# A change to a kernel

A Trainium2 kernel in raw Bass. Each change is traced through the code before it is run; then its result is given, and at the end why.

## The kernel

This version passes the check below. Parts that the changes do not touch are left out, as marked.

~~~python
from contextlib import ExitStack
import concourse.bass as bass
from concourse import mybir
ALU = mybir.AluOpType
ACT = mybir.ActivationFunctionType
F32 = mybir.dt.float32
BF16 = mybir.dt.bfloat16
U32 = mybir.dt.uint32
I32 = mybir.dt.int32
AX_X = mybir.AxisListType.X
P = 128
PATCH = 16
N = 196
HALF = N // 2
D = 128
H = 8
HD = D // H
NE = 8
HID = 256
EPS = 1e-5
RING = 4
LAST_LAG = 8
W2_FROM = 12
CH = 128
NPAIR = NE * (NE - 1) // 2
TO, W_LO, W_HI, XW = 2 * D, 2 * D + 1, 2 * D + 2, 2 * D + 4
HR = 8
XR = 10
WR = 6
WW = 2 * HID + 4
QUAD = 4
JUNK_ROW = float(1 << 20)
NUMBER = float(NE * NE)
STRIP = 32
ROW_BIAS, ROW_MAX, ROW_END = HD, HD + 1, HD + 2
PAIRS = H // 2
T_ORDER = (1, 0, 3, 2)
ROWS, PROJ, TURNED, S1, S2, PV = 0, 1, 2, 3, 5, 7
XBANKS, HBANKS, YBANKS = (0, 2), (3, 4, 5), (6, 7, 1)
class Image:
    def __init__(self, slot, it, lag, count):
        c = slot - lag
        self.ring = c % RING
        self.turn = it + c // RING
        self.ring2, self.turn2 = c % 2, RING // 2 * it + c // 2
        self.n = RING * it + c
        self.live = not isinstance(self.n, int) or 0 <= self.n < count
def wait(eng, sem, value):
    if not isinstance(value, int) or value > 0:
        eng.wait_ge(sem, value)
def freed(eng, *users):
    for img, sem, value in users:
        if img.live:
            wait(eng, sem, value)
            return
def strip(h):
    return h // QUAD, slice(STRIP * (h % QUAD), STRIP * (h % QUAD) + ROW_END)
def vit_block(nc, x, wtok, wqkv, wo, gw1, gw2, wexp, w2, b2, cols, rows, edges, attr, ebw, consts, tri,
              tokens, out):
    NB = x.shape[0]
    NK = x.shape[2]
    NT = NB * N
    TILES = 2 * NB
    SPAN = NT + CH
    SPANS = NPAIR // 2
    NCH = (NT + NPAIR * (CH - 1)) // CH
    EJ = edges.shape[2]
    assert NCH <= P
    with ExitStack() as ctx:
        def sb(name, shape, dt=F32):
            return ctx.enter_context(nc.sbuf_tensor(name, shape, dt))
        def sem(name):
            return ctx.enter_context(nc.semaphore(name))
        ps = ctx.enter_context(nc.psum_tensor("ps", [P, 8, 512], F32))
        xsort = nc.dram_tensor("xsort", ((SPANS + 1) * SPAN, XW), F32, kind="Internal").ap()
        wtok_s = sb("wtok_s", [P, NK, D])
        wqkv_s = sb("wqkv_s", [P, 5, D])
        wo_s = sb("wo_s", [P, D])
        gw1_s = sb("gw1_s", [P, D])
        gw2_s = sb("gw2_s", [P, NE])
        cols_s = sb("cols_s", [P, 6])
        vb_s = sb("vb_s", [HALF, 2, D])
        gb2_s = sb("gb2_s", [HALF, 2, NE])
# ... lines 84 to 89 left out
        plan_in = sb("plan_in", [P, 1 + 2 * NPAIR])
        chunk_row = plan_in[:, 0:1]
        row_steps = plan_in[:, 1:].rearrange("p (a e) -> p a e", a=2)
        lower = sb("lower", [HALF, 2, P], BF16)
        w2_s = sb("w2_s", [P, NPAIR, 2 * HID])
        b2_s = sb("b2_s", [P, NPAIR, 2 * D])
        room1 = sb("room1", [P, max(WR * WW, H * 2 * N)])
        edge_i = room1[:, 0:2 * EJ].bitcast(I32).rearrange("p (a j) -> p a j", a=2)
        edge_f = room1[:, 2 * EJ:4 * EJ].rearrange("p (a j) -> p a j", a=2)
# ... lines 99 to 139 left out
        shift2 = sb("shift2", [HALF, 2])
        room3 = sb("room3", [P, max(RING * 2, XR) * XW])
        xs = room3[0:HALF, 0:RING * 2 * XW].rearrange("p (r c w) -> p r c w", r=RING, c=2)
        xs_cols = sb("xs_cols", [P, N])
# ... lines 144 to 163 left out
        plan = sb("plan", [P, 5, NPAIR])
        limit = sb("limit", [P, NPAIR + 1])
        count_i = sb("count_i", [P, NPAIR], I32)
        chunk = sb("chunk", [P, 8])
        plan_i = sb("plan_i", [1, 2, P], I32)
        filler = sb("filler", [P, XW])
        one_col = sb("one_col", [1, 8])
        xg = room3[:, 0:XR * XW].rearrange("p (r w) -> p r w", r=XR)
        wring = room1[:, 0:WR * WW].rearrange("p (r w) -> p r w", r=WR)
        xg_cols = room2[:, 0:3 * CH].rearrange("p (r n) -> p r n", r=3)
        hid = room2[:, 3 * CH:15 * CH].rearrange("p (r j n) -> p r j n", r=3, j=4)
        ys = patches[:].rearrange("p r k n -> p (r k n)")[:, 0:XR * D].rearrange("p (r d) -> p r d", r=XR)
        c_embed, c_qkv, c_edge, c_misc = sem("c_embed"), sem("c_qkv"), sem("c_edge"), sem("c_misc")
        x_loaded = [sem(f"x_loaded{r}") for r in range(2)]
# ... lines 178 to 181 left out
        embed_done, hrows_done, xncols_done = sem("embed_done"), sem("hrows_done"), sem("xncols_done")
        q_done, k_done, v_done, s1_done, s2_done, pv_done = (
            sem(x) for x in ("q_done", "k_done", "v_done", "s1_done", "s2_done", "pv_done"))
        max_T, sums_T, att_T, o_done, xs_T, gate1_done, gate2_done, rank_done = (
            sem(x) for x in ("max_T", "sums_T", "att_T", "o_done", "xs_T", "gate1_done", "gate2_done", "rank_done"))
# ... lines 187 to 194 left out
            sem(x) for x in ("h2_ready", "stats2_ready", "mv2_ready", "rstd2_ready", "xs_ready"))
        logits_ready, top_ready, top_i_ready, top_f_ready, code_ready, hot_ready = (
            sem(x) for x in ("logits_ready", "top_ready", "top_i_ready", "top_f_ready", "code_ready", "hot_ready"))
        sign_ready, turned_ready, gate_d8_ready, gate_e_ready, gate_step, gate_d_ready, odds_ready, odds_step = (
            sem(x) for x in ("sign_ready", "turned_ready", "gate_d8_ready", "gate_e_ready", "gate_step",
                             "gate_d_ready", "odds_ready", "odds_step"))
        pos_mid = sem("pos_mid")
        w_ready, one_ready = sem("w_ready"), sem("one_ready")
        place_ready, base_mid, base_ready, pos_f_ready, pos_ready = (
            sem(x) for x in ("place_ready", "base_mid", "base_ready", "pos_f_ready", "pos_ready"))
        var_ready, var2_ready, ob_added = sem("var_ready"), sem("var2_ready"), sem("ob_added")
        shift_ready, shift2_ready = sem("shift_ready"), sem("shift2_ready")
        to_ready, tokens_in, steps_in = sem("to_ready"), sem("tokens_in"), sem("steps_in")
        plan_step, chunk_ready, chunk_T, plan_ready, filled = (
            sem(x) for x in ("plan_step", "chunk_ready", "chunk_T", "plan_ready", "filled"))
        w2_in = sem("w2_in")
        xg_loaded = [sem(f"xg_loaded{r}") for r in range(XR)]
        w_loaded = [sem(f"w_loaded{r}") for r in range(WR)]
        y_sent = [sem(f"y_sent{r}") for r in range(XR)]
        y_mid = sem("y_mid")
        xg_T, xg_ready, hid_done, hid_ready, y_done, y_ready = (
            sem(x) for x in ("xg_T", "xg_ready", "hid_done", "hid_ready", "y_done", "y_ready"))
        block = ctx.enter_context(nc.Block())
        def apart(eng, it):
            if not isinstance(it, int):
                eng.sem_inc(gone_on, 1)
        def slots(eng, slot):
            for t in range(NB + LAST_LAG):
                slot(t, 0)
        def place_of(c):
            return 2 * c if 2 * c < NCH else 2 * (c - (NCH + 1) // 2) + 1
        def chunks(one):
            for c in range(NCH):
                one(c)
        def tile_rows(n):
            return h_ring[:, n % HR]
        @block.sync
        def _(sp):
            sp.dma_start(wtok_s[:], wtok).then_inc(c_embed, 16)
            sp.dma_start(cols_s[:], cols).then_inc(c_embed, 16)
            sp.dma_start(patches[:, 0], x[0]).then_inc(x_loaded[0], 16)
            sp.dma_start(ident[:], consts[:, 0:P]).then_inc(c_embed, 16)
            sp.dma_start(wqkv_s[:], wqkv).then_inc(c_qkv, 16)
            sp.dma_start(vb_s[:], rows[0:1, 0:2 * D].to_broadcast([HALF, 2 * D]).rearrange(
                "p (c d) -> p c d", c=2)).then_inc(c_qkv, 16)
            sp.dma_start(wo_s[:], wo).then_inc(c_misc, 16)
# ... lines 241 to 251 left out
            def slot(t, it):
                a = Image(t, it, -1, NB)
                if a.live:
                    wait(sp, embed_done, a.n - 1)
                    apart(sp, it)
                    sp.dma_start(patches[:, a.ring2], x[bass.ds(a.n, 1)].rearrange("o p k n -> p (o k) n")).then_inc(
                        x_loaded[a.ring2], 16)
                if t == 1:
                    sp.wait_ge(memsets, 4)
                    spans = xsort.rearrange("(m r) w -> r m w", r=SPAN)
                    one = filler[:].rearrange("p (o w) -> p o w", o=1)
                    sp.dma_start(spans[0:CH], one.to_broadcast([P, SPANS + 1, XW])).then_inc(filled, 16)
                    sp.dma_start(spans[SPAN - CH:SPAN, 0:SPANS], one.to_broadcast([P, SPANS, XW])).then_inc(filled, 16)
                pair = t - W2_FROM
                if 0 <= pair < NPAIR:
                    sp.dma_start(w2_s[:, pair], w2[pair]).then_inc(w2_in, 16)
                    sp.dma_start(b2_s[:, pair], b2[pair:pair + 1, :].to_broadcast([P, 2 * D])).then_inc(w2_in, 16)
            slots(sp, slot)
            sp.wait_ge(plan_ready, 1)
            for r in range(RING):
                sp.wait_ge(rows_sent[r], 32 * len(range(r, NB, RING)))
            def load(c):
                ring, turn = c % XR, c // XR
                row = sp.value_load(plan_i[0:1, 0, place_of(c):place_of(c) + 1], min_val=0, max_val=SPANS * SPAN)
                wait(sp, y_sent[ring], 16 * turn)
                sp.dma_start(xg[:, ring], xsort[bass.ds(row, CH), :]).then_inc(xg_loaded[ring], 16)
            chunks(load)
            for r in range(XR):
                sp.wait_ge(y_sent[r], 16 * len(range(r, NCH, XR)))
        @block.gpsimd
        def _(pool):
            nc.gpsimd.memset(eb_wide[:], 0.0).then_inc(memsets, 1)
            nc.gpsimd.memset(xs[:, :, :, 2 * D:XW], 0.0).then_inc(memsets, 1)
            nc.gpsimd.memset(filler[:], 0.0).then_inc(memsets, 1)
            pool.wait_ge(memsets, 3)
            nc.gpsimd.memset(filler[:, TO:TO + 1].bitcast(U32), int(JUNK_ROW)).then_inc(memsets, 1)
            nc.gpsimd.memset(rowmax[:], 0.0).then_inc(memsets, 1)
            nc.gpsimd.memset(vaug[:, :, :, :, HD:2 * HD], 1.0).then_inc(memsets, 1)
            nc.gpsimd.memset(power[:], -0.5).then_inc(memsets, 1)
            nc.gpsimd.memset(limit[:], 0.0).then_inc(memsets, 1)
            nc.gpsimd.memset(one_col[:], 0.0).then_inc(memsets, 1)
            nc.gpsimd.memset(plan[:, 3], 1.0).then_inc(memsets, 1)
            pool.wait_ge(memsets, 10)
            pool.wait_ge(tokens_in, 16)
            pool.wait_ge(c_misc, 128)
            def edge_attributes():
                pool.wait_ge(edge_max, 4)
                for c in range(2):
                    pool.indirect_dma_start(attr_s[:, c, :], None, attr, bass.IndirectOffsetOnAxis(
                        ap=last_i[:, c:c + 1], axis=0)).then_inc(attr_in, 16)
            def rsqrt(out_, shift_, mv_, var_, ready, n, it):
                nc.gpsimd.tensor_scalar(shift_, mv_[:, :, 0], -1.0, None, ALU.mult).then_inc(ready[0], 1)
                nc.gpsimd.tensor_scalar(var_, mv_[:, :, 1], EPS, None, ALU.add).then_inc(ready[0], 1)
                pool.wait_ge(ready[0], 2 * (n + 1))
                apart(pool, it)
                nc.gpsimd.tensor_tensor(out_, var_, power[:], ALU.pow).then_inc(ready[1], 1)
                pool.wait_ge(ready[1], n + 1)
                apart(pool, it)
                nc.gpsimd.tensor_tensor(shift_, shift_, out_, ALU.mult).then_inc(ready[2], 1)
            def slot(t, it):
                i0, i1, i6, i7, i8 = (Image(t, it, lag, NB) for lag in (0, 1, 6, 7, 8))
                if t == 2:
                    edge_attributes()
                if i6.live:
                    pool.wait_ge(mv2_ready, 2 * (i6.n + 1))
                    wait(pool, xs_ready, 2 * i6.n)
                    rsqrt(rstd2[:], shift2[:], mv2, var2[:], (var2_ready, rstd2_ready, shift2_ready), i6.n, it)
                if i8.live:
                    pool.wait_ge(pos_ready, i8.n + 1)
                    pool.wait_ge(xs_ready, 2 * (i8.n + 1))
                    pool.wait_ge(to_ready, i8.n + 1)
                    pool.wait_ge(w_ready, 2 * (i8.n + 1))
                    if i8.n == 0:
                        pool.wait_ge(filled, 32)
                    for c in range(2):
                        pool.indirect_dma_start(
                            xsort, bass.IndirectOffsetOnAxis(ap=pos_i[:, i8.ring, c:c + 1], axis=0),
                            xs[:, i8.ring, c, :], None).then_inc(rows_sent[i8.ring], 16)
                if i1.live:
                    pool.wait_ge(xn_ready, 2 * (i1.n + 1))
                    nc.gpsimd.tensor_tensor(tile_rows(i1.n), tile_rows(i1.n), ob_s[:], ALU.add).then_inc(ob_added, 1)
                if i6.live:
                    wait(pool, rows_sent[i6.ring], 32 * i6.turn)
                    nc.gpsimd.tensor_scalar(xs[:, i6.ring, :, TO].bitcast(U32), tokens_s[:], float(N * i6.n), None,
                                            ALU.add).then_inc(to_ready, 1)
                if i0.live:
                    pool.wait_ge(mv_ready, 2 * (i0.n + 1))
                    wait(pool, xn_ready, 2 * i0.n)
                    rsqrt(rstd[:], shift[:], mv, var[:], (var_ready, rstd_ready, shift_ready), i0.n, it)
            slots(pool, slot)
            out_rows = out.rearrange("b n d -> (b n) d")
            def send(c):
                ring = c % XR
                pool.wait_ge(y_ready, c + 1)
                pool.indirect_dma_start(
                    out_rows, bass.IndirectOffsetOnAxis(ap=xg[:, ring, TO:TO + 1].bitcast(U32), axis=0),
                    ys[:, ring, :], None, bounds_check=NT - 1, oob_is_err=False).then_inc(y_sent[ring], 16)
            chunks(send)
        @block.scalar
        def _(act):
            act.dma_start(edge_i, edges).then_inc(c_edge, 16)
            act.dma_start(tok_no, consts[:, P + 2 * NPAIR:P + 2 * NPAIR + N + 1]).then_inc(c_edge, 16)
            act.dma_start(ebw_s[:], ebw[0:1, :].to_broadcast([HALF, 4 * H]).rearrange(
                "p (j h) -> p j h", j=4)).then_inc(c_edge, 16)
            act.wait_ge(c_embed, 48)
            def bias_rows():
                act.wait_ge(bias_T, 1)
                for g in range(2):
                    nc.scalar.activation(k_add[:, g], ps[:, TURNED, g * N:(g + 1) * N], ACT.Identity,
                                         bias=cols_s[:, 3 + g:4 + g]).then_inc(bias_done, 1)
            def normed(img, out_, in_, rstd_, shift_, sems):
                act.wait_ge(sems[0], img.n + 1)
                for c in range(2):
                    nc.scalar.activation(out_(c), in_(c), ACT.Identity, bias=shift_[:, c:c + 1], scale=rstd_[:, c:c + 1]).then_inc(
                                             sems[1], 1)
            def slot(t, it):
                i0, i1, i2, i3, i4, i5, i6, i7, i8 = (Image(t, it, lag, NB) for lag in range(9))
                for s in range(H):
                    if s == 3 and i7.live:
# ... lines 371 to 378 left out
                    if s == 7 and i4.live:
                        act.wait_ge(pv_done, 2 * (i4.n + 1))
                        wait(act, sums_T, i4.n)
                        nc.scalar.activation(sums[:], ps[:, PV, 0:2 * N].rearrange("p (g n) -> p g n", g=2),
# ... lines 383 to 420 left out
                        normed(i6, lambda c: xs[:, i6.ring, c, 0:D], lambda c: xs[:, i6.ring, c, D:2 * D], rstd2, shift2,
                               (shift2_ready, xs_ready))
                    if s % 2 == 0:
                        img, u = (i3, 0) if s == 6 else (i4, s // 2 + 1)
                        if img.live:
                            h = 2 * T_ORDER[u]
                            act.wait_ge(s2_done, PAIRS * img.n + u + 1)
                            wait(act, pv_done, 2 * img.n + h // QUAD - 1)
                            nc.scalar.activation(probs[:, h:h + 2].rearrange("p h c n -> p h (c n)"),
                                                 ps[0:HALF, S2:S2 + 2, 0:2 * N], ACT.Exp,
                                                 scale=float(HD) ** -0.5).then_inc(probs_ready, 1)
            slots(act, slot)
            AHEAD = 4
            def load(c):
                ring = c % WR
                p = act.value_load(plan_i[0:1, 1, place_of(c):place_of(c) + 1], min_val=0, max_val=NPAIR - 1)
                wait(act, hid_done, c - WR + 1)
                wait(act, hid_ready, 4 * (c - WR + 1))
                act.dma_start(wring[:, ring], wexp[bass.ds(p, 1)].rearrange("o p w -> p (o w)")).then_inc(
                    w_loaded[ring], 16)
            def turned(c):
                act.wait_ge(xg_T, c + 1)
                wait(act, hid_done, c - 2)
                nc.scalar.activation(xg_cols[:, c % 3], ps[:, XBANKS[c % 2], 0:CH], ACT.Copy).then_inc(xg_ready, 1)
            def gelu(c):
                r3, ring = c % 3, c % WR
                wait(act, y_done, c - 2)
                act.wait_ge(hid_done, c + 1)
                for j in range(4):
                    nc.scalar.activation(hid[:, r3, j], ps[:, HBANKS[r3], j * CH:(j + 1) * CH], ACT.Gelu,
                                         bias=wring[:, ring, 2 * HID + j:2 * HID + j + 1]).then_inc(hid_ready, 1)
                if c + 2 < NCH:
                    turned(c + 2)
                if c + AHEAD < NCH:
                    load(c + AHEAD)
            act.wait_ge(memsets, 10)
            nc.scalar.activation(one_col[:], one_col[:], ACT.Gelu).then_inc(one_ready, 1)
            act.wait_ge(plan_ready, 1)
            act.wait_ge(pv_done, 2 * NB)
            for c in range(AHEAD):
                load(c)
            turned(0)
            turned(1)
            chunks(gelu)
        @block.vector
        def _(dve):
            v = nc.vector
            dve.wait_ge(c_edge, 48)
            v.tensor_copy(edge_f, edge_i).then_inc(edge_step, 1)
            v.tensor_copy(tok_no16, tok_no[:, 0:N]).then_inc(edge_step, 1)
            v.memset(edge_last16, 0.0).then_inc(edge_step, 1)
            dve.wait_ge(edge_step, 3)
            for j in range(2):
                v.tensor_scalar(edge_ok[:, j], edge_f[:, j], 0.0, None, ALU.is_ge).then_inc(edge_step, 1)
            dve.wait_ge(edge_step, 5)
            for j in range(2):
                v.scalar_tensor_tensor(edge_ok[:, 2 + j], edge_f[:, j], float(N), edge_ok[:, j],
                                       ALU.is_lt, ALU.mult).then_inc(edge_step, 1)
            dve.wait_ge(edge_step, 7)
# ... lines 480 to 482 left out
            dve.wait_ge(edge_step, 9)
            def edge_hits(first, end):
                for j in range(first, end, 2):
                    before = 9 + 2 * j
                    for a in range(2):
                        if j:
                            dve.wait_ge(edge_step, before - 1 + a)
                        v.tensor_scalar(edge_hit[:, a], tok_no16, edge_f[:, 1, j + a:j + a + 1],
                                        edge_key[:, j + a:j + a + 1], ALU.is_equal, ALU.mult).then_inc(edge_step, 1)
                    for a in range(2):
                        dve.wait_ge(edge_step, before + 1 + a)
                        v.tensor_tensor(edge_last16[:, a], edge_last16[:, a], edge_hit[:, a],
                                        ALU.max).then_inc(edge_step, 1)
            def edge_end():
                es = 9 + 2 * EJ
                dve.wait_ge(edge_step, es)
                v.tensor_tensor(edge_hit[:, 0], edge_last16[:, 0], edge_last16[:, 1], ALU.max).then_inc(edge_step, 1)
                dve.wait_ge(edge_step, es + 1)
                v.tensor_scalar(edge_last, edge_hit[:, 0], 0.0, tok_no[:, N:N + 1], ALU.is_gt, ALU.mult).then_inc(
                    edge_step, 1)
                dve.wait_ge(edge_step, es + 2)
                v.tensor_tensor(edge_last, edge_last, edge_hit[:, 0], ALU.add).then_inc(edge_T, 1)
# ... lines 505 to 507 left out
            def norm_stats(rows_, ready, s_):
                for c in range(2):
                    v.bn_stats(s_[:, c], rows_[:, c]).then_inc(ready, 1)
            def norm_aggr(img, sems, s_, m_):
                dve.wait_ge(sems[0], 2 * (img.n + 1))
                for c in range(2):
                    v.bn_aggr(m_[:, c], s_[:, c]).then_inc(sems[1], 1)
            def column_bias():
# ... lines 516 to 524 left out
                for c in range(2):
                    for j in range(3):
                        v.scalar_tensor_tensor(eb[:, c], ebw_s[:, j], attr_s[:, c, j:j + 1],
                                               ebw_s[:, 3] if j == 0 else eb[:, c], ALU.mult, ALU.add).then_inc(
                                                   edge_max, 1)
                        dve.wait_ge(edge_max, 5 + 4 * c + j)
                    v.tensor_scalar(eb[:, c], eb[:, c], last[:, 1, c:c + 1], None, ALU.mult).then_inc(edge_max, 1)
                dve.wait_ge(bias_done, 2)
                first_k = kside[:, 0].rearrange("p g n -> p (g n)")
                v.tensor_tensor(first_k, ps[:, TURNED, 0:2 * N], first_k, ALU.add).then_inc(bias_done, 1)
            def slot(t, it):
                i0, i1, i2, i3, i4, i5, i6, i7, i8 = (Image(t, it, lag, NB) for lag in range(9))
                if t == 1:
                    edge_hits(EJ // 4, EJ // 2)
# ... lines 539 to 542 left out
                for s in range(H):
                    if s == 0 and i3.live:
                        dve.wait_ge(v_done, i3.n + 1)
                        if i7.live:
                            dve.wait_ge(gate2_done, i7.n + 1)
                        wait(dve, pv_done, 2 * (i3.n - 3))
                        v.tensor_tensor(vaug[:, i3.ring, :, :, 0:HD], ps[0:HALF, PROJ, 0:2 * D].rearrange(
                            "p (c h d) -> p c h d", c=2, h=H), vb_s[:].rearrange("p c (h d) -> p c h d", h=H),
# ... lines 551 to 559 left out
                    if s == 1 and i7.live:
# ... lines 561 to 563 left out
                        v.tensor_tensor(gate_e[:], top[:, i7.ring], top[:, i7.ring, :, 0:1].to_broadcast([HALF, 2, NE]),
                                        ALU.subtract).then_inc(gate_d8_ready, 1)
                    if s == 1 and i8.live:
                        n, pair_w = i8.n, xs[:, i8.ring]
                        dve.wait_ge(odds_ready, n + 1)
                        v.tensor_scalar(odds1[:], odds[:], 1.0, None, ALU.add).then_inc(odds_step, 1)
                        dve.wait_ge(odds_step, n + 1)
                        v.reciprocal(pair_w[:, :, W_LO], odds1[:]).then_inc(w_ready, 1)
# ... lines 572 to 577 left out
                    if s == 2 and i7.live:
                        dve.wait_ge(top_i_ready, 2 * (i7.n + 1))
                        v.tensor_scalar(top_f[:], top_i[:, :, 0:2], NUMBER, None, ALU.add).then_inc(top_f_ready, 1)
                    if s == 2 and i5.live:
                        dve.wait_ge(rden_ready, i5.n + 1)
# ... lines 583 to 595 left out
                    if s == 4 and i3.live:
                        dve.wait_ge(max_T, i3.n + 1)
                        q = qside[:, i3.ring].rearrange("p g n -> p (g n)")
                        v.tensor_tensor(q, q, ps[:, ROWS, 0:2 * N], ALU.subtract).then_inc(max_taken, 1)
                    if s == 5 and i1.live:
                        dve.wait_ge(k_done, i1.n + 1)
                        wait(dve, s2_done, PAIRS * (i1.n - 3))
                        if t == 1:
                            for g in range(2):
                                v.tensor_scalar(kside[:, i1.ring, g], ps[:, PROJ, g * N:(g + 1) * N],
                                                cols_s[:, 3 + g:4 + g], None, ALU.add).then_inc(k_ready, 1)
                        else:
                            v.tensor_tensor(kside[:, i1.ring].rearrange("p g n -> p (g n)"), ps[:, PROJ, 0:2 * N],
                                            k_add[:].rearrange("p g n -> p (g n)"), ALU.add).then_inc(k_ready, 2)
# ... lines 610 to 621 left out
                    if s == 6 and i5.live:
                        dve.wait_ge(o_done, i5.n + 1)
                        dve.wait_ge(ob_added, i5.n + 1)
                        wait(dve, rows_sent[i5.ring], 32 * i5.turn)
                        v.tensor_tensor(xs[:, i5.ring, :, D:2 * D], ps[0:HALF, TURNED, 0:2 * D].rearrange(
                            "p (c d) -> p c d", c=2), tile_rows(i5.n), ALU.add).then_inc(h2_ready, 1)
# ... lines 628 to 642 left out
                    if s % 2 == 0:
                        img, p = (i3, 3) if s == 0 else (i2, s // 2 - 1)
                        if img.live:
                            dve.wait_ge(s1_done, PAIRS * img.n + p + 1)
# ... lines 647 to 650 left out
                    if s == 7 and i7.live:
# ... lines 652 to 663 left out
                        dve.wait_ge(pos_f_ready, n + 1)
                        wait(dve, rows_sent[i7.ring], 32 * i7.turn)
                        v.scalar_tensor_tensor(pos_i[:, i7.ring], pos[:], -1.0, pos[:], ALU.mult, ALU.max).then_inc(
                            pos_ready, 1)
                        dve.wait_ge(turned_ready, n + 1)
                        v.scalar_tensor_tensor(gate_d[:], gate_e[:, :, 1], -1.0, turned_rec[:], ALU.add,
                                               ALU.mult).then_inc(gate_d_ready, 1)
            slots(dve, slot)
            steps = [0]
            def step(ins):
                steps[0] += 1
                ins.then_inc(plan_step, 1)
                dve.wait_ge(plan_step, steps[0])
            fin = base[:, NB % RING, 0]
            dve.wait_ge(base_ready, NB + 1)
            dve.wait_ge(memsets, 10)
            dve.wait_ge(steps_in, 16)
            count, rounded, ends, ones, hits = (plan[:, i] for i in range(5))
            expert, start, lim, off, row, last_pair, origin, way = (chunk[:, i:i + 1] for i in range(8))
            step(v.tensor_tensor(count, fin, first_row[:], ALU.subtract))
            step(v.tensor_scalar(limit[:, 0:NPAIR], count, -float(CH), 0.0, ALU.add, ALU.max))
            step(v.tensor_scalar(count, count, float(CH - 1), None, ALU.add))
            step(v.tensor_copy(count_i[:], count))
            step(v.tensor_scalar(count_i[:], count_i[:], 7, 7, ALU.logical_shift_right, ALU.logical_shift_left))
            step(v.tensor_copy(rounded, count_i[:]))
            step(v.tensor_tensor_scan(ends, ones, rounded, 0.0, ALU.mult, ALU.add))
            step(v.scalar_tensor_tensor(hits, ends, chunk_row, ones, ALU.is_le, ALU.mult, accum_out=expert))
            step(v.scalar_tensor_tensor(hits, ends, chunk_row, rounded, ALU.is_le, ALU.mult, accum_out=start))
            step(v.tensor_tensor(count, limit[:, 1:NPAIR + 1], limit[:, 0:NPAIR], ALU.subtract))
            step(v.scalar_tensor_tensor(hits, ends, chunk_row, count, ALU.is_le, ALU.mult, accum_out=lim))
            step(v.tensor_tensor(lim, lim, limit[:, 0:1], ALU.add))
            step(v.tensor_tensor(off, chunk_row, start, ALU.subtract))
            step(v.tensor_tensor(off, off, lim, ALU.min))
            step(v.scalar_tensor_tensor(hits, ends, chunk_row, row_steps[:, 0], ALU.is_le, ALU.mult, accum_out=origin))
            step(v.scalar_tensor_tensor(hits, ends, chunk_row, row_steps[:, 1], ALU.is_le, ALU.mult, accum_out=way))
            step(v.scalar_tensor_tensor(off, way, 1.0, off, ALU.add, ALU.mult))
            step(v.tensor_tensor(row, off, origin, ALU.add))
            v.tensor_scalar(last_pair, expert, float(NPAIR - 1), None, ALU.min).then_inc(chunk_ready, 1)
            dve.wait_ge(chunk_T, 1)
            v.tensor_copy(plan_i[:], ps[0:1, PROJ, 0:2 * P].rearrange("p (a c) -> p a c", a=2)).then_inc(plan_ready, 1)
            def based(c):
                ring, turn = c % XR, c // XR
                p = dve.value_load(plan_i[0:1, 1, place_of(c):place_of(c) + 1], min_val=0, max_val=NPAIR - 1)
                dve.wait_ge(xg_loaded[ring], 16 * (turn + 1))
                wait(dve, y_sent[ring], 16 * turn)
                b2_p = b2_s[:, bass.ds(p, 1), :].rearrange("p o d -> p (o d)")
                v.scalar_tensor_tensor(ys[:, ring], b2_p[:, 0:D], xg[:, ring, W_LO:W_LO + 1], xg[:, ring, D:2 * D],
                                       ALU.mult, ALU.add).then_inc(y_mid, 1)
                dve.wait_ge(y_mid, 3 * c + 1 - (c > 0))
                v.scalar_tensor_tensor(ys[:, ring], b2_p[:, D:2 * D], xg[:, ring, W_HI:W_HI + 1], ys[:, ring],
                                       ALU.mult, ALU.add).then_inc(y_mid, 1)
            def weighted(c):
                r3, ring = c % 3, c % XR
                dve.wait_ge(y_done, c + 1)
                v.scalar_tensor_tensor(ys[:, ring], ps[:, YBANKS[r3], 0:D], xg[:, ring, W_LO:W_LO + 1], ys[:, ring],
                                       ALU.mult, ALU.add).then_inc(y_mid, 1)
                dve.wait_ge(y_mid, 3 * (c + 1) + 2 * (c + 1 < NCH))
                v.scalar_tensor_tensor(ys[:, ring], ps[:, YBANKS[r3], D:2 * D], xg[:, ring, W_HI:W_HI + 1], ys[:, ring],
                                       ALU.mult, ALU.add).then_inc(y_ready, 1)
            def all_three(c):
                if c + 1 < NCH:
                    based(c + 1)
                weighted(c)
            dve.wait_ge(plan_ready, 1)
            dve.wait_ge(w2_in, 32 * NPAIR)
            based(0)
            chunks(all_three)
        @block.tensor
        def _(pe):
# ... lines 733 to 747 left out
            def embed(img, part):
                if part == 0:
                    pe.wait_ge(x_loaded[img.ring2], 16 * (img.turn2 + 1))
                for k in range(part * NK // 2, (part + 1) * NK // 2):
                    last_ = mm(ps[:, ROWS, 0:N], wtok_s[:, k], patches[:, img.ring2, k], start=(k == 0),
                               stop=(k == NK - 1))
                if part == 1:
                    last_.then_inc(embed_done, 1)
            def attend(img, g):
                pe.wait_ge(probs_ready, PAIRS * img.n + 2 * (g + 1))
                if g == 0:
                    pe.wait_ge(v_ready, img.n + 1)
                    wait(pe, sums_ready, img.n)
                for c in range(2):
                    for j in range(QUAD):
                        h = QUAD * g + j
                        last_ = mm(ps[2 * HD * j:2 * HD * (j + 1), PV, g * N:(g + 1) * N], vaug[:, img.ring, c, h],
                                   probs[:, h, c], start=(c == 0), stop=(c == 1))
                last_.then_inc(pv_done, 1)
            def slot(t, it):
                ahead, i0, i1, i2, i3, i4, i5, i6, i7, i8 = (Image(t, it, lag, NB) for lag in range(-1, 9))
                def scores(s):
                    rows_, p = (i3, 3) if s == 0 else (i2, s // 2 - 1)
                    turned_, u = (i3, 0) if s == 6 else (i4, s // 2 + 1)
                    if rows_.live:
                        wait(pe, max_ready, PAIRS * rows_.n + p)
# ... lines 774 to 910 left out
            def chunk_turn():
                pe.wait_ge(chunk_ready, 1)
                pe.wait_ge(plan_step, 18)
                for i, col in enumerate((4, 5)):
                    last_ = tr(ps[0:1, PROJ, i * P:(i + 1) * P], chunk[:, col:col + 1], ident[:])
                last_.then_inc(chunk_T, 1)
            def turn_x(c):
                ring, turn = c % XR, c // XR
                pe.wait_ge(xg_loaded[ring], 16 * (turn + 1))
                tr(ps[:, XBANKS[c % 2], 0:CH], xg[:, ring, 0:D], ident[:]).then_inc(xg_T, 1)
            def hidden(c):
                r3, ring, turn = c % 3, c % WR, c // WR
                pe.wait_ge(xg_ready, c + 1)
                pe.wait_ge(w_loaded[ring], 16 * (turn + 1))
                for j in range(4):
                    last_ = mm(ps[:, HBANKS[r3], j * CH:(j + 1) * CH], wring[:, ring, j * P:(j + 1) * P],
                               xg_cols[:, r3], start=True, stop=True)
                last_.then_inc(hid_done, 1)
            def outputs(c):
                r3 = c % 3
                p = pe.value_load(plan_i[0:1, 1, place_of(c):place_of(c) + 1], min_val=0, max_val=NPAIR - 1)
                wait(pe, y_ready, c - 2)
                pe.wait_ge(hid_ready, 4 * (c + 1))
                for e in range(2):
                    for j in range(2):
                        last_ = mm(ps[:, YBANKS[r3], e * D:(e + 1) * D], hid[:, r3, 2 * e + j],
                                   w2_s[:, bass.ds(p, 1), (2 * e + j) * D:(2 * e + j + 1) * D].rearrange(
                                       "p o d -> p (o d)"), start=(j == 0), stop=(j == 1))
                last_.then_inc(y_done, 1)
            def all_three(c):
                if c + 2 < NCH:
                    turn_x(c + 2)
                if c + 1 < NCH:
                    hidden(c + 1)
                outputs(c)
            chunk_turn()
            pe.wait_ge(w2_in, 32 * NPAIR)
            turn_x(0)
            turn_x(1)
            hidden(0)
            chunks(all_three)
def kernel(**inputs):
# ... lines 953 to 964 left out
    def in_strips(w):
        wide = np.zeros((H, STRIP) + w.shape[1:], f32)
        wide[:, 0:HD] = w.reshape((H, HD) + w.shape[1:])
        return wide.reshape((2, P) + w.shape[1:])
    def bias_strips(b, row):
        wide = in_strips(b).reshape(H, STRIP)
        wide[:, row] = 1.0
        return wide.reshape(2, P)
    wqkv = np.concatenate([in_strips(a["L0_attn_q_w"]), in_strips(a["L0_attn_k_w"]), a["L0_attn_v_w"][None]]).transpose(
        2, 0, 1)
    gh = a["L0_ffn_gw1"].shape[1]
# ... lines 976 to 983 left out
    b1 = a["L0_ffn_be1"].reshape(NE, 2, P).transpose(0, 2, 1)
    wexp = np.stack([np.concatenate([a["L0_ffn_we1"][i], a["L0_ffn_we1"][j], b1[i], b1[j]], axis=1) for i, j in pairs])
    w2 = np.stack([np.concatenate([w2[i], w2[j]], axis=1) for i, j in pairs])
    b2 = np.stack([np.concatenate([a["L0_ffn_be2"][i], a["L0_ffn_be2"][j]]) for i, j in pairs])
    cols = np.stack([a["L0_tok_b"], *bias_strips(a["L0_attn_q_b"], ROW_BIAS), *bias_strips(a["L0_attn_k_b"], ROW_MAX),
                     gb1], axis=1)
    rows = np.concatenate([a["L0_attn_v_b"]] * 2 + [a["L0_ffn_gb2"]] * 2 + [a["L0_attn_o_b"]] * 2)[None]
    ne = a["L0_attn_edge_index"].shape[1]
    edges = a["L0_attn_edge_index"].reshape(2, P, ne // P).transpose(1, 0, 2)
    attr = np.zeros((ne, 4), f32)
    attr[:, 0:3] = a["L0_attn_edge_attr"]
    ebw = np.concatenate([a["L0_attn_eb_w"].T.reshape(-1), a["L0_attn_eb_b"]])[None]
    span = nb * N + CH
    first = [e // 2 * span if e % 2 == 0 else -(e // 2 * span + span - 1) for e in range(NPAIR)]
    lowest = [e // 2 * span + e % 2 * (span - CH) for e in range(NPAIR + 1)]
    way = [1 - 2 * (e % 2) for e in range(NPAIR + 1)]
    every = lambda r: np.broadcast_to(np.asarray(r, f32)[None], (P, len(r)))
    consts = np.concatenate(
        [np.eye(P, dtype=f32), every([(NUMBER + i) * (NUMBER + j) for i, j in pairs]), every(first), every(range(N)),
         (np.arange(P, dtype=f32) * (ne // P))[:, None], (np.arange(P, dtype=f32) * CH)[:, None],
         every(np.diff(lowest)), every(np.diff(way))], axis=1)
    import ml_dtypes
# ... lines 1006 to 1009 left out
    for name, v in (("x", x), ("wtok", wtok), ("wqkv", wqkv), ("wo", a["L0_attn_o_w"].T), ("gw1", gw1), ("gw2", gw2),
                    ("wexp", wexp), ("w2", w2), ("b2", b2), ("cols", cols), ("rows", rows), ("edges", edges),
                    ("attr", attr), ("ebw", ebw), ("consts", consts), ("tri", tri), ("tokens", tokens)):
        v = np.ascontiguousarray(v)
        arrays[name + "_in"] = v
        args.append(nc.dram_tensor(name + "_in", v.shape, mybir.dt.from_np(v.dtype), kind="ExternalInput").ap())
    out = nc.dram_tensor("h_out", (nb, N, D), F32, kind="ExternalOutput").ap()
# ... lines 1017 to 1020 left out
~~~

## The check

Each version is built for the chip and then run in the instruction-level simulator with its race detector on. The run must end, and the outputs must be finite and agree with the reference within bounds. A version can fail by a data race, a semaphore race, a deadlock, NaN or inf, wrong values, a read of memory that it has not written, or a refusal by the build. The simulator fills memory that was never written with NaN and refuses most reads of bytes that still belong to an earlier tile.

## Change 1, to the kernel above

~~~diff
--- before.py
+++ after.py
@@ -65,7 +65,7 @@
     SPANS = NPAIR // 2
     NCH = (NT + NPAIR * (CH - 1)) // CH
     EJ = edges.shape[2]
-    assert NCH <= P
+    assert NCH - NPAIR <= P
     with ExitStack() as ctx:
         def sb(name, shape, dt=F32):
             return ctx.enter_context(nc.sbuf_tensor(name, shape, dt))
@@ -207,7 +207,7 @@
         to_ready, tokens_in, steps_in = sem("to_ready"), sem("tokens_in"), sem("steps_in")
         plan_step, chunk_ready, chunk_T, plan_ready, filled = (
             sem(x) for x in ("plan_step", "chunk_ready", "chunk_T", "plan_ready", "filled"))
-        w2_in = sem("w2_in")
+        w2_in, sends_issued = sem("w2_in"), sem("sends_issued")
         xg_loaded = [sem(f"xg_loaded{r}") for r in range(XR)]
         w_loaded = [sem(f"w_loaded{r}") for r in range(WR)]
         y_sent = [sem(f"y_sent{r}") for r in range(XR)]
@@ -222,7 +222,8 @@
             for t in range(NB + LAST_LAG):
                 slot(t, 0)
         def place_of(c):
-            return 2 * c if 2 * c < NCH else 2 * (c - (NCH + 1) // 2) + 1
+            c, late = c - NPAIR, NCH - NPAIR
+            return 2 * c if 2 * c < late else 2 * (c - (late + 1) // 2) + 1
         def chunks(one):
             for c in range(NCH):
                 one(c)
@@ -267,14 +268,23 @@
                     sp.dma_start(w2_s[:, pair], w2[pair]).then_inc(w2_in, 16)
                     sp.dma_start(b2_s[:, pair], b2[pair:pair + 1, :].to_broadcast([P, 2 * D])).then_inc(w2_in, 16)
             slots(sp, slot)
-            sp.wait_ge(plan_ready, 1)
+            sp.wait_ge(pv_done, 2 * NB)
+            for c in range(WR):
+                sp.dma_start(wring[:, c], wexp[c]).then_inc(w_loaded[c], 16)
             for r in range(RING):
                 sp.wait_ge(rows_sent[r], 32 * len(range(r, NB, RING)))
             def load(c):
                 ring, turn = c % XR, c // XR
-                row = sp.value_load(plan_i[0:1, 0, place_of(c):place_of(c) + 1], min_val=0, max_val=SPANS * SPAN)
-                wait(sp, y_sent[ring], 16 * turn)
-                sp.dma_start(xg[:, ring], xsort[bass.ds(row, CH), :]).then_inc(xg_loaded[ring], 16)
+                if c == NPAIR:
+                    sp.wait_ge(plan_ready, 1)
+                if c < NPAIR:
+                    first = c // 2 * SPAN + c % 2 * (SPAN - CH)
+                    wait(sp, y_sent[ring], 16 * turn)
+                    sp.dma_start(xg[:, ring], xsort[first:first + CH, :]).then_inc(xg_loaded[ring], 16)
+                else:
+                    row = sp.value_load(plan_i[0:1, 0, place_of(c):place_of(c) + 1], min_val=0, max_val=SPANS * SPAN)
+                    wait(sp, y_sent[ring], 16 * turn)
+                    sp.dma_start(xg[:, ring], xsort[bass.ds(row, CH), :]).then_inc(xg_loaded[ring], 16)
             chunks(load)
             for r in range(XR):
                 sp.wait_ge(y_sent[r], 16 * len(range(r, NCH, XR)))
@@ -339,9 +349,13 @@
                     wait(pool, xn_ready, 2 * i0.n)
                     rsqrt(rstd[:], shift[:], mv, var[:], (var_ready, rstd_ready, shift_ready), i0.n, it)
             slots(pool, slot)
+            pool.sem_inc(sends_issued, 1)
             out_rows = out.rearrange("b n d -> (b n) d")
             def send(c):
                 ring = c % XR
+                if c == NPAIR:
+                    for r in range(XR):
+                        pool.wait_ge(y_sent[r], 16 * len(range(r, NPAIR, XR)))
                 pool.wait_ge(y_ready, c + 1)
                 pool.indirect_dma_start(
                     out_rows, bass.IndirectOffsetOnAxis(ap=xg[:, ring, TO:TO + 1].bitcast(U32), axis=0),
@@ -433,11 +447,18 @@
             AHEAD = 4
             def load(c):
                 ring = c % WR
-                p = act.value_load(plan_i[0:1, 1, place_of(c):place_of(c) + 1], min_val=0, max_val=NPAIR - 1)
-                wait(act, hid_done, c - WR + 1)
-                wait(act, hid_ready, 4 * (c - WR + 1))
-                act.dma_start(wring[:, ring], wexp[bass.ds(p, 1)].rearrange("o p w -> p (o w)")).then_inc(
-                    w_loaded[ring], 16)
+                if c == NPAIR:
+                    act.wait_ge(plan_ready, 1)
+                if c < NPAIR:
+                    wait(act, hid_done, c - WR + 1)
+                    wait(act, hid_ready, 4 * (c - WR + 1))
+                    act.dma_start(wring[:, ring], wexp[c]).then_inc(w_loaded[ring], 16)
+                else:
+                    p = act.value_load(plan_i[0:1, 1, place_of(c):place_of(c) + 1], min_val=0, max_val=NPAIR - 1)
+                    wait(act, hid_done, c - WR + 1)
+                    wait(act, hid_ready, 4 * (c - WR + 1))
+                    act.dma_start(wring[:, ring], wexp[bass.ds(p, 1)].rearrange("o p w -> p (o w)")).then_inc(
+                        w_loaded[ring], 16)
             def turned(c):
                 act.wait_ge(xg_T, c + 1)
                 wait(act, hid_done, c - 2)
@@ -451,14 +472,10 @@
                                          bias=wring[:, ring, 2 * HID + j:2 * HID + j + 1]).then_inc(hid_ready, 1)
                 if c + 2 < NCH:
                     turned(c + 2)
-                if c + AHEAD < NCH:
+                if WR <= c + AHEAD < NCH:
                     load(c + AHEAD)
             act.wait_ge(memsets, 10)
             nc.scalar.activation(one_col[:], one_col[:], ACT.Gelu).then_inc(one_ready, 1)
-            act.wait_ge(plan_ready, 1)
-            act.wait_ge(pv_done, 2 * NB)
-            for c in range(AHEAD):
-                load(c)
             turned(0)
             turned(1)
             chunks(gelu)
@@ -678,11 +695,12 @@
             dve.wait_ge(base_ready, NB + 1)
             dve.wait_ge(memsets, 10)
             dve.wait_ge(steps_in, 16)
+            dve.wait_ge(sends_issued, 1)
             count, rounded, ends, ones, hits = (plan[:, i] for i in range(5))
             expert, start, lim, off, row, last_pair, origin, way = (chunk[:, i:i + 1] for i in range(8))
             step(v.tensor_tensor(count, fin, first_row[:], ALU.subtract))
             step(v.tensor_scalar(limit[:, 0:NPAIR], count, -float(CH), 0.0, ALU.add, ALU.max))
-            step(v.tensor_scalar(count, count, float(CH - 1), None, ALU.add))
+            step(v.tensor_scalar(count, limit[:, 0:NPAIR], float(CH - 1), None, ALU.add))
             step(v.tensor_copy(count_i[:], count))
             step(v.tensor_scalar(count_i[:], count_i[:], 7, 7, ALU.logical_shift_right, ALU.logical_shift_left))
             step(v.tensor_copy(rounded, count_i[:]))
@@ -692,7 +710,7 @@
             step(v.tensor_tensor(count, limit[:, 1:NPAIR + 1], limit[:, 0:NPAIR], ALU.subtract))
             step(v.scalar_tensor_tensor(hits, ends, chunk_row, count, ALU.is_le, ALU.mult, accum_out=lim))
             step(v.tensor_tensor(lim, lim, limit[:, 0:1], ALU.add))
-            step(v.tensor_tensor(off, chunk_row, start, ALU.subtract))
+            step(v.scalar_tensor_tensor(off, chunk_row, float(CH), start, ALU.add, ALU.subtract))
             step(v.tensor_tensor(off, off, lim, ALU.min))
             step(v.scalar_tensor_tensor(hits, ends, chunk_row, row_steps[:, 0], ALU.is_le, ALU.mult, accum_out=origin))
             step(v.scalar_tensor_tensor(hits, ends, chunk_row, row_steps[:, 1], ALU.is_le, ALU.mult, accum_out=way))
@@ -703,10 +721,13 @@
             v.tensor_copy(plan_i[:], ps[0:1, PROJ, 0:2 * P].rearrange("p (a c) -> p a c", a=2)).then_inc(plan_ready, 1)
             def based(c):
                 ring, turn = c % XR, c // XR
-                p = dve.value_load(plan_i[0:1, 1, place_of(c):place_of(c) + 1], min_val=0, max_val=NPAIR - 1)
+                if c < NPAIR:
+                    b2_p = b2_s[:, c]
+                else:
+                    p = dve.value_load(plan_i[0:1, 1, place_of(c):place_of(c) + 1], min_val=0, max_val=NPAIR - 1)
+                    b2_p = b2_s[:, bass.ds(p, 1), :].rearrange("p o d -> p (o d)")
                 dve.wait_ge(xg_loaded[ring], 16 * (turn + 1))
                 wait(dve, y_sent[ring], 16 * turn)
-                b2_p = b2_s[:, bass.ds(p, 1), :].rearrange("p o d -> p (o d)")
                 v.scalar_tensor_tensor(ys[:, ring], b2_p[:, 0:D], xg[:, ring, W_LO:W_LO + 1], xg[:, ring, D:2 * D],
                                        ALU.mult, ALU.add).then_inc(y_mid, 1)
                 dve.wait_ge(y_mid, 3 * c + 1 - (c > 0))
@@ -928,7 +949,10 @@
                 last_.then_inc(hid_done, 1)
             def outputs(c):
                 r3 = c % 3
-                p = pe.value_load(plan_i[0:1, 1, place_of(c):place_of(c) + 1], min_val=0, max_val=NPAIR - 1)
+                if c == NPAIR:
+                    pe.wait_ge(plan_ready, 1)
+                p = c if c < NPAIR else pe.value_load(plan_i[0:1, 1, place_of(c):place_of(c) + 1], min_val=0,
+                                                      max_val=NPAIR - 1)
                 wait(pe, y_ready, c - 2)
                 pe.wait_ge(hid_ready, 4 * (c + 1))
                 for e in range(2):
~~~

### Trace

1. Hunks in order.
- The assert becomes `NCH - NPAIR <= P`.
- A semaphore `sends_issued` is added.
- `place_of` is re-based by NPAIR = 28.
- SP drops its opening `plan_ready` wait, waits on `pv_done`, loads `wring[:, 0..5]` and loads chunks 0..27 from fixed `xsort` rows.
- Pool raises `sends_issued` and, at send 28, waits on all `y_sent`.
- ACT `load` has a static half. The ACT prologue loses `plan_ready`, `pv_done` and four loads.
- DVE waits on `sends_issued`, and two plan steps change arithmetic.
- `based` and `outputs` use a static pair for c < 28, and PE waits on `plan_ready` only at c == 28.

2. Static rows. `first = c // 2 * SPAN + c % 2 * (SPAN - CH)`: c=0 gives 0, c=1 gives SPAN-128, c=27 gives 13*SPAN+SPAN-128. These are the bases in `lowest` on the host. Even pairs grow upward and odd ones downward. The two counts of a span sum to at most NT, and SPAN = NT+128, so the first 128 rows of one side never reach the other side's rows. Pairs with fewer than 128 rows end in filler rows, whose token JUNK_ROW exceeds `bounds_check`. Closed.

3. Plan arithmetic. `limit` is max(count-128, 0). The rounded-up (limit+127) >> 7 << 7 gives the late chunks of each pair. `off` = chunk_row + 128 - start, then min with `lim` = count-128: a first late chunk of a pair with 200 rows gives min(128, 72) = 72, so rows 72..199. A place past the end has lim = 0, so off = 0 and the row is 14*SPAN, the extra filler span. Each step is replaced one for one, so `pe.wait_ge(plan_step, 18)` still fits. For c=28, `place_of` gives 0. Late chunks number (NT-28)//128 by NCH. With few active pairs the need could reach (NT-1)//128, but NB is not printed, so that stays unproved and unlikely.

4. Double writes of `out`. Late chunk 72..199 rewrites rows of a static chunk. Pool at c == 28 waits `16 * len(range(r, 28, 10))`: 48 for r = 0..7 and 32 for r = 8, 9, equal to its own 28 sends. Static chunks have disjoint tokens. No deadlock, since those sends are already issued. Good.

5. `w_loaded`. SP raises rings 0..5 once. ACT's first load is c = 6, issued in `gelu(2)` because `WR <= c + AHEAD` first holds at c = 2. It waits `hid_done` 1 and `hid_ready` 4. `hidden(0)` waited `w_loaded[0]` at 16, so the second increment follows the first wait. `hidden(6)` waits 32. Ordered through PE.

6. `wring` in room1. Its old tenants include the edge arrays, and by size H*2*N probably `probs`, whose declaration is not printed. SP waits `pv_done` 2*NB, after every `attend`. Other room1 tenants are in unprinted lines.

7. `xg` in room3 over `xs`. SP waits all `rows_sent` before load 0. These follow the indirect reads of `xs`, which follow the position and weight chain. Pool waited `filled` 32 before its first scatter. Closed for memory.

8. `sends_issued`. Pool raises it after its slots, and those need only DVE slot work. DVE waits after its own slots. No cycle.

9. The removed waits. `plan_ready` used to stand before SP's first load and ACT's first load. What did it order besides `plan_i`? DVE's producer is:
`v.tensor_copy(plan_i[:], ps[0:1, PROJ, 0:2 * P]...).then_inc(plan_ready, 1)`.
That reads PSUM bank PROJ = 1, partition 0, columns 0..255. Before the change, `plan_ready` → `xg_loaded[0]` → `turn_x(0)` put all chunk work on PE after this read.

10. Who writes bank 1 afterwards? `YBANKS = (6, 7, 1)`, and `outputs(2)` has r3 = 2, so it writes `ps[:, YBANKS[2], e * D:(e + 1) * D]`, which is bank 1, columns 0..255, all partitions. The words overlap exactly on partition 0. XBANKS (0, 2) and HBANKS (3, 4, 5) avoid bank 1.

11. Is `outputs(2)` ordered after the copy? PE after `chunk_turn` runs: wait `w2_in`, `turn_x(0)`, `turn_x(1)`, `hidden(0)`, then `all_three`. In `outputs(2)`:
- `if c == NPAIR: pe.wait_ge(plan_ready, 1)` is skipped; p = 2 is static.
- `wait(pe, y_ready, c - 2)` has value 0, and `wait` emits nothing for 0.
- `pe.wait_ge(hid_ready, 12)` comes from ACT.
ACT's `gelu(2)` waits `y_done` 0, which emits nothing, and `hid_done` 3, from PE. `turned(0..2)` wait `xg_T`, from PE; `wait(act, hid_done, c - 2)` is likewise PE. `hidden(0..2)` wait `xg_ready` from ACT and `w_loaded[0..2]` from SP. `turn_x(0..4)` wait `xg_loaded[0..4]` from SP, whose loads at turn 0 have `wait(sp, y_sent[ring], 0)`, nothing.

12. Could some other path carry DVE's copy back? `sends_issued`, `chunk_ready` and `plan_step` are all raised before the copy. The copy starts after `chunk_T` 1, which PE raises and then leaves behind. The next DVE signal that PE observes is `y_ready` 1, in `outputs(3)`. `y_sent` reaches SP first at load 10. `w2_in` comes from SP DMAs at early slots. `one_ready` is raised by ACT. ACT first meets `plan_ready` in load 28. So the read by DVE and the matmul write of `outputs(2)` have no edge between them.

13. Likelihood in time. After `chunk_T` the copy is one short DVE instruction, while PE has three chunks of transposes, matmuls and GELU round trips to pass. The values would most likely be right. Yet the Trainium skill's PSUM page says engines run without arbitration on one bank and quadrant, and the overlap here must be guarded by a semaphore; elapsed time is not one.

14. Remaining places. `ys` from `based(0)` follows DVE's plan in program order, and PE's reads of `patches` are long past. room2 users `xg_cols` and `hid` are written after `xg_T`, hence after `chunk_ready`, hence after DVE's slots. DVE and PE `value_load`s for c ≥ 28 follow `plan_ready`. `b2_s[:, c]` is covered by the `w2_in` wait. Operands are legal: `scalar_tensor_tensor` with a float and SBUF columns.

15. Weighing. Rows, plan arithmetic, counts and semaphores hold in the printed lines. The one fault is the lost order between DVE's read of bank 1 into `plan_i` and PE's `outputs(2)` into the same words. It exists on every schedule as a missing edge, so a detector that follows semaphore order should report it as a data race before any value is compared. The residual chance of passing is that a detector looking only at overlap in time sees nothing.

Verdict before the run: it fails with a data race (chance of passing: 12 in 100).

### Result

The version failed with a data race.

~~~text
PsumBankConflict: PSUM bank conflict (core 0): PE WRITE(ps) and the earlier DVE READ(ps) both use PSUM bank 1, partitions 0-31, and nothing orders them: the earlier instruction is DVE instruction #2927 and engine PE is only synchronized with DVE instructions through #2926.
Prior Instruction I-15911 : DVE TensorCopy wait:S[chunk_T]>=1 out=[dt.int32@plan_i_set:[[256, 1], [1, 256]]] in=[dt.float32@ps_set+512:[[4096, 1], [1, 256]]]  update:S[plan_ready]++1
Current Instruction I-27056 :  PE Matmult wait:S[hid_ready]>=12 out=[dt.float32@ps_set+512:[[4096, 128], [1, 128]]] in=[dt.float32@w2_s_set+1024:[[14336, 128], [1, 128]], dt.float32@room2_set+1408:[[2832, 128], [1, 128]]] start_tensor_calc=True stop_tensor_calc=False tile_size=(128, 128) tile_position=(0, 0) 
~~~

## Trying a fix

Steps 9 to 12 found it: DVE #2927 is the `plan_i` copy from bank 1, and the matmul waiting `hid_ready` 12 is `outputs(2)`. PE knows DVE only through #2926. PE must wait on `plan_ready` before its first bank 1 output, c = 2.

~~~diff
--- before.py
+++ after.py
@@ -950,5 +950,5 @@
             def outputs(c):
                 r3 = c % 3
-                if c == NPAIR:
+                if c == 2:
                     pe.wait_ge(plan_ready, 1)
                 p = c if c < NPAIR else pe.value_load(plan_i[0:1, 1, place_of(c):place_of(c) + 1], min_val=0,
~~~

The copy raises `plan_ready`, so every bank 1 matmul from `outputs(2)` on now follows it; the wait also still precedes PE's `value_load` at c = 28. No cycle arises: the copy needs `chunk_T`, which PE raised before any output. The risks left are late-chunk counts for an unprinted `NB` and a later conflict that the stop hid. The rows, semaphore counts and other banks trace as ordered, so passing is likely. Chance of passing: 87 in 100.

The patched version passed the check.

The run confirms that the copy now precedes the bank 1 write; the patched version was not run on a chip. The patch cures the fault and gives up the overlap with the copy of `outputs(2)` and of what PE issues behind it, `turn_x(5)` and `hidden(4)`; `outputs(3)` already waits on `y_ready`. "PE must wait" is too strict: a wait on `plan_ready` by ACT in `gelu(2)`, before its activations, would order the two through `hid_ready`. For some `NB`, 34 for one, few active pairs can need one late chunk more than `NCH` holds, `(NT - 1) // 128` against `(NT - 28) // 128`; that place still needs mending.

## Why change 1 failed

The deciding rule, in the message and on the Trainium skill's PSUM page, is that two engines on one bank and quadrant need an order, because the hardware does not arbitrate. Before the change, the early `plan_ready` waits of SP and ACT gave it through `xg_loaded` and `w_loaded`. A chip has no protection if the copy is late: a collision, or a plan overwritten before it is copied.

The trace in hindsight. The verdict before the run was right; steps 9 to 12 decided it, and their finding holds. The "early slots" of `w2_in` in step 12 are slots 12 to 39, by `W2_FROM` and NPAIR; no DVE signal from the copy reaches PE through them. Step 8 is worded too narrowly: Pool's slots do not "need only DVE slot work", since they also wait on `xs_ready`, which ACT's `normed` raises, and on `filled` from SP's DMAs. Those come from slot work too, so its "No cycle" stands. Step 3 left the count of late chunks "unproved", because NB is not printed. The patched version keeps that arithmetic and passes, which settles it for the test's inputs only. Step 15 therefore goes too far where it says that the counts hold and that there is one fault. Step 6 rested on unprinted `room1` tenants, and the pass shows that the checker found no conflict there. Step 13's timing estimate was not run.

To carry over. When a wait on a result is moved later because its data is no longer needed early, list the accesses that the wait ordered, here the later writers of the PSUM bank that its producer reads, reused by `YBANKS`, and check that another wait, direct or through other engines, still orders each one that can conflict.
